# A change to a kernel

A Trainium2 kernel in raw Bass. Each change is traced through the code before it is run; then its result is given, and at the end why.

## The inputs

The reference program's inputs, by name, type and shape:

~~~text
x: float32 [16, 128, 256]
ctx_1024: float32 [16, 128, 256]
L0_xattn_w_q: float32 [256, 256]
L0_xattn_w_kv: float32 [256, 32]
L0_xattn_w_concat: float32 [256, 256]
L0_ffn_attn_nw: float32 [256]
L0_ffn_attn_nb: float32 [256]
L0_ffn_wg: float32 [256, 8]
L0_ffn_inter_w: float32 [8, 256, 1024]
L0_ffn_inter_b: float32 [8, 1024]
L0_ffn_output_w: float32 [8, 1024, 256]
L0_ffn_output_b: float32 [8, 256]
L0_ffn_res_inter_w: float32 [256, 1024]
L0_ffn_res_inter_b: float32 [1024]
L0_ffn_res_output_w: float32 [1024, 256]
L0_ffn_res_output_b: float32 [256]
L0_ffn_res_coef: float32 [256, 2]
~~~

## The kernel

This version passes the check below. Parts that the changes do not touch are left out, as marked.

~~~python
import concourse.bass as bass
from concourse import mybir
from contextlib import ExitStack
def xattn_moe_ffn_kernel(nc, x, ctx, w_q, w_kv, w_c, nw, nb, wg, inter_w, inter_b, output_w, output_b,
                         res_inter_w, res_inter_b, res_output_w, res_output_b, res_coef, out):
    f32 = mybir.dt.float32
    f32r = mybir.dt.float32r
    bf16 = mybir.dt.bfloat16
    f16 = mybir.dt.float16
    u32 = mybir.dt.uint32
    ALU = mybir.AluOpType
    ACT = mybir.ActivationFunctionType
    AX = mybir.AxisListType.X
    P = 128
    NBATCH, L, D = x.shape
    S = NBATCH * L
    DH = w_kv.shape[1] // 2
    NH = D // DH
    E, _, F = inter_w.shape
    KC = D // P
    FC = F // P
    T = 2
    UT = T * P
    U = S // UT
    CAP = -(-S // E)
    assert CAP == UT and L == P and KC == 2
    N = U + E
    REP = 6
    QPART = (0, 0, 0, 1, 1, 2)
    KPART = (0, 1, 2, 0, 1, 0)
    KS = REP * DH
    VW = 3 * DH + 1
    NG = E + 2
    SCALE = float(DH) ** -0.5
    ROW = D + 2
    R_RES, R_NW, R_NB = E * FC, E * FC + FC, E * FC + FC + KC
    NVEC = R_NB + KC
    x_v = x.rearrange("(u t) p d -> u p t d", t=T)
    ctx_v = ctx.rearrange("(u t) p d -> u p t d", t=T)
    out_v = out.rearrange("(b p) d -> b p d", p=P)
    dram_q = nc.dram_tensor("dram_q", [2, 3, D, UT], bf16).ap()
    disp = nc.dram_tensor("dispatched", [E * CAP + S, ROW], f32).ap()
    plan = [("small", 0), ("ln1", 0), ("wload", 0)]
    def front(u):
        return [("xn", u), ("tr", u), ("qkv", u), ("vt", u), ("stack", u)]
    def scores(u):
        return [("A", u, 0), ("A", u, 1), ("M", u)]
    def back(u):
        return [("B", u, 0), ("B", u, 1), ("PV", u, 0), ("PV", u, 1), ("oT", u), ("proj", u), ("ln2", u)]
    def gate(u):
        return [("cT", u), ("lg", u), ("lgT", u), ("loc", u)]
    def mlp(n):
        return [("up", n, c) for c in range(FC // 2)]
    def down(n):
        return [("down", n, t) for t in range(T)]
    def split(j):
        return [("wsplit", j)] + ([("wload", j + 1)] if j + 1 < 2 * E + 2 else [])
    def merge(main, extra):
        merged, done = [], 0
        for i, step in enumerate(main):
            merged.append(step)
            upto = (i + 1) * len(extra) // len(main)
            merged += extra[done:upto]
            done = upto
        return merged
    plan += front(0) + [("ln1", 1)] + scores(0) + front(1) + split(0) + split(1)
    for u in range(U):
        attention = back(u)
        if u + 1 < U:
            attention += scores(u + 1)
        attention += gate(u)
        if u + 2 < U:
            attention += front(u + 2)
        plan += merge(attention, (mlp(u - 1) if u >= 1 else []) + (down(u - 2) if u >= 2 else []))
    plan += split(2)
    for n in range(U - 1, N):
        if n >= U:
            plan += [("ein", n - U)]
        plan += merge(mlp(n), down(n - 1))
        if n - U + 1 < E:
            j = 2 * (n - U + 1) + 2
            plan += (split(j) if j > 2 else []) + split(j + 1)
    plan += down(N - 1)
    plan += [("end", 0)]
    with ExitStack() as ex:
        def sb(name, shape, dt, stack=ex):
            return stack.enter_context(nc.sbuf_tensor(name, shape, dt))
        ident = sb("ident", [P, P], f32)
        tri = sb("tri", [P, P], bf16)
        ones = sb("ones", [P, P], bf16)
        past = sb("past", [P, NBATCH], f32)
# ... lines 92 to 114 left out
        slot = sb("slot", [P, NBATCH], u32)
        core = sb("core", [P, 2, T, ROW], f32)
        t32 = sb("t32", [P, KC, UT], f32)
        xin_hi = sb("xin_hi", [P, 2, KC, UT], f32r)
        xin_lo = sb("xin_lo", [P, 2, KC, UT], f32r)
        h32 = sb("h32", [P, 2, 2, UT], f32)
        h_hi = sb("h_hi", [P, 2, FC, UT], f32r)
        h_lo = sb("h_lo", [P, 2, FC, UT], f32r)
        dtmp = sb("dtmp", [P, 2, D], f32)
        raw = sb("raw", [P, 2048], f32)
        w1r_hi = sb("w1r_hi", [P, KC, F], f32r)
        w1r_lo = sb("w1r_lo", [P, KC, F], f32r)
        w2r_hi = sb("w2r_hi", [P, FC, D], f32r)
        w2r_lo = sb("w2r_lo", [P, FC, D], f32r)
        wg_raw = sb("wg_raw", [P, KC, NG], f32)
        wg_hi = sb("wg_hi", [P, KC, NG], f32r)
        wg_lo = sb("wg_lo", [P, KC, NG], f32r)
        lgs = sb("lgs", [NG, UT], f32)
        gmax = sb("gmax", [P, T, 2], f32)
# ... lines 134 to 138 left out
        before = sb("before", [P, T, E], bf16)
# ... lines 140 to 151 left out
        xn = sb("xn", [P, T, D], f32, att)
# ... lines 153 to 176 left out
        p_hi = sb("p_hi", [P, 2, NH, P], f16, att)
        p_lo = sb("p_lo", [P, 2, NH, P], f16, att)
        p32 = sb("p32", [P, 2, 4, P], f32, att)
        o_sum = sb("o_sum", [P, NH, DH], f32, att)
        o_rec = sb("o_rec", [P, NH], f32, att)
        o_rows = sb("o_rows", [P, T, D], f32, att)
        oT_hi = sb("oT_hi", [P, KC, UT], f32r, att)
        oT_lo = sb("oT_lo", [P, KC, UT], f32r, att)
        att.close()
        w1e_hi = sb("w1e_hi", [P, KC, F], f32r)
        w1e_lo = sb("w1e_lo", [P, KC, F], f32r)
        w2e_hi = sb("w2e_hi", [P, FC, D], f32r)
        w2e_lo = sb("w2e_lo", [P, FC, D], f32r)
        drow = sb("drow", [P, 2, T, ROW], f32)
        rowid = sb("rowid", [P, 2, T], u32)
        accg = sb("accg", [P, 2, T, D], f32)
        yrow = sb("yrow", [P, 2, D], f32)
        W1 = [(w1r_hi, w1r_lo), (w1e_hi, w1e_lo)]
        W2 = [(w2r_hi, w2r_lo), (w2e_hi, w2e_lo)]
        def wset(n):
            return 0 if n < U else (n - U + 1) % 2
        bank = [ex.enter_context(nc.psum_tensor(f"bank{i}", [P, 512], f32)) for i in range(4)]
        pv = ex.enter_context(nc.psum_tensor("pv", [P, NH, 64], f32))
        ubank = [ex.enter_context(nc.psum_tensor(f"ubank{i}", [P, 2, UT], f32)) for i in range(2)]
        mbank, sbank = bank[0:2], bank[2:4]
        sems = {}
        def sem(name):
            if name not in sems:
                sems[name] = ex.enter_context(nc.semaphore(name))
            return sems[name]
        FREED = {
# ... lines 208 to 216 left out
        USES = {"small": ["vec"], "tr": ["ctxT", "xT"], "qkv": ["q", "kv"], "vt": ["v"], "M": ["M"], "oT": ["oT"],
# ... lines 218 to 229 left out
        def _(sp):
            def small(_):
                sp.dma_start(xs[:, 0:T, :], x_v[0]).then_inc(sem("x_in0"), 16)
                sp.dma_start(ctxs[:, :, :], ctx_v[0]).then_inc(sem("ctx_in"), 16)
# ... lines 234 to 251 left out
                for b in range(E // 2):
                    sp.dma_start(disp[b * 2 * CAP:(b + 1) * 2 * CAP, :].rearrange("(t p) d -> p t d", p=P),
                                 zrow[:, :, :]).then_inc(sem("disp_zero"), 16)
                sp.dma_start(out[S:S + 2 * CAP, :].rearrange("(t p) d -> p t d", p=P), zrow[:, :, 0:D])\
                  .then_inc(sem("acc_out"), 16)
            def ctx_load(u):
                sp.wait_ge(sem("ctxT_done"), u)
                sp.dma_start(ctxs[:, :, :], ctx_v[u]).then_inc(sem("ctx_in"), 16)
            def wload(j):
                if j >= 1:
                    sp.wait_ge(sem("w_lo"), j)
                e = j // 2 - 1
                src1 = res_inter_w if j < 2 else inter_w[e]
                src2 = res_output_w if j < 2 else output_w[e]
                if j % 2 == 0:
                    sp.dma_start(raw[:, :].rearrange("p (k f) -> p k f", k=KC),
                                 src1.rearrange("(k p) f -> p k f", p=P)).then_inc(sem("raw_in"), 16)
                else:
                    sp.dma_start(raw[:, :].rearrange("p (c d) -> p c d", c=FC),
                                 src2.rearrange("(c p) d -> p c d", p=P)).then_inc(sem("raw_in"), 16)
            def stack(u):
                r = u % 2
                sp.wait_ge(sem("q_parts"), u + 1)
                if u >= 2:
                    sp.wait_ge(sem(f"stack_in{r}"), 12 * 16 * (u // 2))
                sp.dma_start(dram_q[r].rearrange("a (m p) t -> p a m t", p=P), qpart[:, :, :, :])\
                  .then_inc(sem("q_spill"), 16)
                sp.wait_ge(sem("k_parts"), u + 1)
                if u >= 2:
                    sp.wait_ge(sem("b_done"), 8 * (u - 1))
                for i, part in enumerate(KPART):
                    sp.dma_start(kstack[i * DH:(i + 1) * DH, r, :], kpart[:, part, :])\
                      .then_inc(sem(f"stack_in{r}"), 16)
                sp.wait_ge(sem("q_spill"), 16 * (u + 1))
                for i, part in enumerate(QPART):
                    sp.dma_start(qstack[i * DH:(i + 1) * DH, r, :, :],
                                 dram_q[r, part].rearrange("(h d) t -> d h t", d=DH))\
                      .then_inc(sem(f"stack_in{r}"), 16)
            def maxima(u):
                sp.wait_ge(sem("m_split"), u + 1)
                for b in range(T):
                    for part in range(2):
                        sp.dma_start(qstack[KS + part:KS + part + 1, u % 2, :, b * P:(b + 1) * P],
                                     nmax[b * NH:(b + 1) * NH, part, :]).then_inc(sem(f"m_in{u % 2}"), 16)
            def expert_in(e):
                if e == 0:
                    for r in range(2):
                        sp.wait_ge(sem(f"disp_in{r}"), 16 * T * U // 2)
                if e >= 2:
                    sp.wait_ge(sem("down_read"), T * (U + e - 1))
                sp.dma_start(outb[:, e % 2, :], output_b[e].partition_broadcast(P)).then_inc(sem(f"outb_in{e % 2}"), 16)
                sp.dma_start(drow[:, e % 2, :, :], disp[e * CAP:(e + 1) * CAP, :].rearrange("(t p) d -> p t d", p=P))\
                  .then_inc(sem(f"drow_in{e % 2}"), 16)
            def down(n, t):
                if n < U:
                    sp.wait_ge(sem("acc_ready"), T * n + t + 1)
                    sp.dma_start(out_v[T * n + t], xs[:, T * n + t, :]).then_inc(sem("acc_out"), 16)
            def end(_):
                sp.wait_ge(sem("acc_out"), 16 * (NBATCH + 1))
# ... lines 311 to 329 left out
        def _(pool):
            steps = [0]
            def own(ins):
                steps[0] += 1
                ins.then_inc(sem("pool_step"), 1)
                pool.wait_ge(sem("pool_step"), steps[0])
            def small(_):
                own(pool.memset(ident[:, :], 0.0))
                pool.affine_select(out=ident[:, :], in_=ident[:, :], compare_op=ALU.not_equal, fill=1.0, base=0,
# ... lines 339 to 354 left out
                pool.memset(zrow[:, :, D + 1], 0.0).then_inc(sem("zrow_ready"), 1)
            def ln1(part):
                a, b = (0, T) if part == 0 else (T, NBATCH)
                pool.wait_ge(sem("mhalf_ready"), 1)
                pool.wait_ge(sem("ln1_var"), part + 1)
                pool.tensor_tensor(rs1[:, a:b], va1[:, a:b], mhalf[:, a:b], ALU.pow).then_inc(sem("ln1_rs"), 1)
            def ln2(u):
                c = slice(T * u, T * u + T)
                pool.wait_ge(sem("ln2_var"), u + 1)
                own(pool.tensor_tensor(y1[:, c], va2[:, c], mhalf[:, c], ALU.pow))
                own(pool.tensor_tensor(ysq[:, c], y1[:, c], y1[:, c], ALU.mult))
                own(pool.tensor_tensor(ysq[:, c], ysq[:, c], mv2[:, c, 1], ALU.mult))
                own(pool.tensor_scalar(vr2[:, c], ysq[:, c], 1e-12, None, ALU.add))
                own(pool.tensor_tensor(y2[:, c], vr2[:, c], mhalf[:, c], ALU.pow))
                pool.tensor_scalar(oneplus[:, c], y1[:, c], 1.0, None, ALU.add).then_inc(sem("ln2_done"), 1)
                pool.tensor_tensor(mrs[:, c], y1[:, c], mv2[:, c, 0], ALU.mult).then_inc(sem("ln2_done"), 1)
                pool.tensor_tensor(cscale[:, c], y1[:, c], y2[:, c], ALU.mult).then_inc(sem("ln2_done"), 1)
            def wsplit(j):
                w = wset(0 if j < 2 else U + j // 2 - 1)
                hi, lo = (W1 if j % 2 == 0 else W2)[w]
                hi = hi[:, :, :].rearrange("p a b -> p (a b)")
                lo = lo[:, :, :].rearrange("p a b -> p (a b)")
                for q in range(4):
                    c = slice(512 * q, 512 * q + 512)
                    pool.wait_ge(sem("w_hi"), 4 * j + q + 1)
                    ins = pool.tensor_tensor(lo[:, c], raw[:, c], hi[:, c].bitcast(f32), ALU.subtract)
                ins.then_inc(sem("w_lo"), 1)
            def scatter(u):
                pool.wait_ge(sem("slot_ready"), u + 1)
                if u == 0:
                    pool.wait_ge(sem("disp_zero"), 16 * (E // 2))
                for t in range(T):
                    i = T * u + t
                    pool.indirect_dma_start(out=disp[:, :], in_=core[:, u % 2, t, :], in_offset=None,
                                            out_offset=bass.IndirectOffsetOnAxis(ap=slot[:, i:i + 1], axis=0))\
                        .then_inc(sem(f"disp_in{u % 2}"), 16)
            def expert_in(e):
                pool.wait_ge(sem("rowid_ready"), e + 1)
                if e == 0:
                    pool.wait_ge(sem("acc_out"), 16 * (NBATCH + 1))
                if e >= 2:
                    pool.wait_ge(sem("y_ready"), T * (e - 1))
                    for t in range(T):
                        pool.wait_ge(sem(f"y_out{t}"), 16 * (e - 1))
                for t in range(T):
                    pool.indirect_dma_start(out=accg[:, e % 2, t, :], in_=out[:, :], out_offset=None,
                                            in_offset=bass.IndirectOffsetOnAxis(ap=rowid[:, e % 2, t:t + 1], axis=0))\
                        .then_inc(sem(f"accg_in{e % 2}"), 16)
            def down(n, t):
                e = n - U
                if e < 0:
                    return
                pool.wait_ge(sem("y_ready"), T * e + t + 1)
                pool.indirect_dma_start(out=out[:, :], in_=yrow[:, t, :], in_offset=None,
                                        out_offset=bass.IndirectOffsetOnAxis(ap=rowid[:, e % 2, t:t + 1], axis=0))\
                    .then_inc(sem(f"y_out{t}"), 16)
            def end(_):
                for t in range(T):
                    pool.wait_ge(sem(f"y_out{t}"), 16 * E)
            for step in plan:
                kind, k = step[0], step[1:]
                if kind == "small":
                    small(*k)
                elif kind == "ln1":
                    ln1(*k)
                elif kind == "ln2":
                    ln2(*k)
                elif kind == "wsplit":
                    wsplit(*k)
                elif kind == "loc":
                    scatter(*k)
                elif kind == "ein":
                    expert_in(*k)
                elif kind == "down":
                    down(*k)
                elif kind == "end":
                    end(*k)
        @block.tensor
        def _(pe):
            def claim(*key):
                held_before = before_it[key]
                if held_before is not None:
                    name, value = FREED[held_before[0]]
                    pe.wait_ge(sem(name), value(*held_before[1:]))
                return mbank[place[key]]
            def transposes(dst, src, done):
                for kc in range(KC):
                    for t in range(T):
                        o = kc * UT + t * P
                        last = nc.tensor.transpose(dst[:, o:o + P], src[:, t, kc * P:(kc + 1) * P], ident[:, :])
                last.then_inc(sem(done), 1)
            def product3(dst, w_hi, w_lo, v_hi, v_lo):
                n = len(w_hi)
                for kc in range(n):
                    nc.tensor.matmul(dst, w_hi[kc], v_hi[kc], start=(kc == 0), stop=False)
                    nc.tensor.matmul(dst, w_hi[kc], v_lo[kc], start=False, stop=False)
                    last = nc.tensor.matmul(dst, w_lo[kc], v_hi[kc], start=False, stop=(kc == n - 1))
                return last
            def chunks(a, cols=slice(None)):
                return [a[:, kc, cols] for kc in range(KC)]
            def small(_):
                pe.wait_ge(sem("ident_ready"), 1)
                pe.wait_ge(sem("vec_in"), 64)
                b = claim("vec", 0)
                nc.tensor.transpose(b[:, 0:NVEC], vrow[0:NVEC, :], ident[0:NVEC, 0:NVEC]).then_inc(sem("vec_done"), 1)
            def tr(u):
                pe.wait_ge(sem("ctx_in"), 16 * (u + 1))
                transposes(claim("ctxT", u), ctxs, "ctxT_done")
                pe.wait_ge(sem("xn_ready"), u + 1)
                transposes(claim("xT", u), xn, "xT_done")
            def qkv(u):
                if u == 0:
                    pe.wait_ge(sem("smallw_lo"), 4)
                b = claim("q", u)
                pe.wait_ge(sem("x_split"), u + 1)
                for m in range(KC):
                    c = slice(m * P, (m + 1) * P)
# ... lines 472 to 474 left out
                b = claim("kv", u)
                pe.wait_ge(sem("ctx_split"), u + 1)
                product3(b[0:64, 0:UT], chunks(wkv_hi), chunks(wkv_lo), chunks(cT_hi), chunks(cT_lo))\
                    .then_inc(sem("kv_done"), 1)
            def vt(u):
                b = claim("v", u)
                pe.wait_ge(sem("vT_ready"), u + 1)
                for t in range(T):
                    last = nc.tensor.transpose(b[:, 32 * t:32 * t + 32], vT[32:64, t * P:(t + 1) * P],
                                               ident[32:64, 32:64])
                last.then_inc(sem("v_done"), 1)
            def score_max(u, b):
                r = u % 2
                if b == 0:
                    pe.wait_ge(sem(f"stack_in{r}"), 12 * 16 * (u // 2 + 1))
                for g in range(4):
                    i = 8 * u + 4 * b + g
                    s_free(i, u, "A")
                    for h in range(4):
                        last = nc.tensor.matmul(s_bank(i, u, "A")[:, h * P:(h + 1) * P],
                                                qstack[0:KS, r, 4 * g + h, b * P:(b + 1) * P],
                                                kstack[0:KS, r, b * P:(b + 1) * P], start=True, stop=True)
                    last.then_inc(sem("a_done"), 1)
            def s_bank(i, u, kind):
                return sbank[i % 2]
            def s_free(i, u, kind):
                prev = s_prev[(kind, i)]
                if prev is not None:
                    pe.wait_ge(sem("a_read" if prev[0] == "A" else "b_exp"), prev[1] + 1)
            def max_rows(u):
                b = claim("M", u)
                pe.wait_ge(sem("a_read"), 8 * (u + 1))
                nc.tensor.transpose(b[0:T * NH, 0:P], smax[:, :], ident[:, :]).then_inc(sem("m_done"), 1)
            def scores_T(u, b):
                r = u % 2
                if b == 0:
                    pe.wait_ge(sem(f"m_in{r}"), 4 * 16 * (u // 2 + 1))
                for g in range(4):
                    i = 8 * u + 4 * b + g
                    s_free(i, u, "B")
                    nc.tensor.matmul(s_bank(i, u, "B")[:, :], kstack[:, r, b * P:(b + 1) * P],
                                     qstack[:, r, 4 * g:4 * g + 4, b * P:(b + 1) * P], start=True, stop=True)\
                        .then_inc(sem("b_done"), 1)
            def weigh(u, b):
                i = T * u + b
                pe.wait_ge(sem("v_parts"), u + 1)
                pe.wait_ge(sem("p_lo"), 4 * (i + 1))
                if i >= 1:
                    pe.wait_ge(sem("o_ready"), i)
                for h in range(NH):
                    nc.tensor.matmul(pv[:, h, 0:VW], p_hi[:, i % 2, h, :], vparts[:, u % 2, b, :],
                                     start=True, stop=False)
                    last = nc.tensor.matmul(pv[:, h, 0:VW], p_lo[:, i % 2, h, :], vparts[:, u % 2, b, :],
                                            start=False, stop=True)
                last.then_inc(sem("pv_done"), 1)
            def oT(u):
                b = claim("oT", u)
                pe.wait_ge(sem("o_ready"), T * (u + 1))
                transposes(b, o_rows, "oT_done")
            def proj(u):
                b = claim("proj", u)
                pe.wait_ge(sem("oT_split"), u + 1)
                for t in range(T):
                    c = slice(t * P, (t + 1) * P)
                    last = product3(b[:, t * D:(t + 1) * D], chunks(oT_hi, c), chunks(oT_lo, c),
                                    chunks(wc_hi), chunks(wc_lo))
                last.then_inc(sem("proj_done"), 1)
            def cT(u):
                b = claim("cT", u)
                pe.wait_ge(sem("core_ready"), u + 1)
                transposes(b, core[:, u % 2, :, 0:D], "cT_done")
            def lg(u):
                b = claim("lg", u)
                pe.wait_ge(sem("xin_lo"), u + 1)
                product3(b[0:NG, 0:UT], chunks(wg_hi), chunks(wg_lo), chunks(xin_hi[:, u % 2, :, :]),
                         chunks(xin_lo[:, u % 2, :, :])).then_inc(sem("lg_done"), 1)
            def lgT(u):
                b = claim("lgT", u)
                pe.wait_ge(sem("lg_copied"), u + 1)
                for t in range(T):
                    last = nc.tensor.transpose(b[:, t * NG:(t + 1) * NG], lgs[0:NG, t * P:(t + 1) * P],
                                               ident[0:NG, 0:NG])
                last.then_inc(sem("lgT_done"), 1)
            def loc(u):
                b = claim("loc", u)
                if u == 0:
                    pe.wait_ge(sem("route_const"), 6)
                pe.wait_ge(sem("onehot_ready"), u + 1)
                for t in range(T):
                    o = b[:, t * E:(t + 1) * E]
                    nc.tensor.matmul(o, tri[:, :], onehot[:, t, :], start=True, stop=False)
                    last = nc.tensor.matmul(o, ones[:, :], before[:, t, :], start=False, stop=True)
                last.then_inc(sem("loc_done"), 1)
            def ein(e):
                b = claim("cT", U + e)
                pe.wait_ge(sem(f"drow_in{e % 2}"), 16 * (e // 2 + 1))
                transposes(b, drow[:, e % 2, :, 0:D], "cT_done")
            def up(n, c2):
                i = (FC // 2) * n + c2
                w_hi, w_lo = W1[wset(n)]
                if c2 == 0:
                    pe.wait_ge(sem("xin_lo"), n + 1)
                    pe.wait_ge(sem("w_lo"), 1 if n < U else 2 * (n - U) + 3)
                if i >= 2:
                    pe.wait_ge(sem("gelu_done"), 2 * (i - 1))
                v_hi, v_lo = chunks(xin_hi[:, n % 2, :, :]), chunks(xin_lo[:, n % 2, :, :])
                for j in range(2):
                    c = slice((2 * c2 + j) * P, (2 * c2 + j + 1) * P)
                    last = product3(ubank[i % 2][:, j, :], chunks(w_hi, c), chunks(w_lo, c), v_hi, v_lo)
                last.then_inc(sem("up_done"), 1)
            def down(n, t):
                b = claim("down", n, t)
                w_hi, w_lo = W2[wset(n)]
                if t == 0:
                    pe.wait_ge(sem("h_lo"), (FC // 2) * (n + 1))
                    pe.wait_ge(sem("w_lo"), 2 if n < U else 2 * (n - U) + 4)
                c = slice(t * P, (t + 1) * P)
                product3(b[:, 0:D], [h_hi[:, n % 2, f, c] for f in range(FC)],
                         [h_lo[:, n % 2, f, c] for f in range(FC)],
                         [w_hi[:, f, :] for f in range(FC)], [w_lo[:, f, :] for f in range(FC)])\
                    .then_inc(sem("down_done"), 1)
            s_prev, s_order = {}, []
            for step in plan:
                if step[0] in ("A", "B"):
                    for g in range(4):
# ... lines 600 to 609 left out
        def _(act):
            def copy(dst, src, scale=1.0):
                return nc.scalar.activation(dst, src, ACT.Copy, scale=scale)
            def small(_):
                act.wait_ge(sem("small_in"), 16 * 6)
                act.wait_ge(sem("wkv_zero"), 1)
                for hi, rw in ((wq_hi, wq_raw), (wkv_hi, wkv_raw), (wc_hi, wc_raw), (wg_hi, wg_raw)):
                    copy(hi[:, :, :], rw[:, :, :]).then_inc(sem("smallw_hi"), 1)
            def tr(u):
                act.wait_ge(sem("ctxT_done"), u + 1)
                if u >= 1:
                    act.wait_ge(sem("kv_done"), u)
                copy(cT_hi[:, :, :], mbank[place[("ctxT", u)]][:, :].rearrange("p (k t) -> p k t", k=KC))\
                    .then_inc(sem("ctx_hi"), 1)
                act.wait_ge(sem("xT_done"), u + 1)
                copy(xT_hi[:, :, :], mbank[place[("xT", u)]][:, :].rearrange("p (k t) -> p k t", k=KC))\
                    .then_inc(sem("x_hi"), 1)
            def qkv(u):
                act.wait_ge(sem("q_done"), u + 1)
                if u >= 1:
# ... lines 630 to 636 left out
                b = mbank[place[("kv", u)]]
                copy(kpart[:, 0, :], b[0:DH, 0:UT]).then_inc(sem("k_hi"), 1)
                copy(vT[32:64, :], b[32:64, 0:UT]).then_inc(sem("vT_ready"), 1)
            def max_rows(u):
                act.wait_ge(sem("m_done"), u + 1)
                if u >= 1:
                    act.wait_ge(sem(f"m_in{(u - 1) % 2}"), 4 * 16 * ((u - 1) // 2 + 1))
                copy(nmax[:, 0, :], mbank[place[("M", u)]][0:T * NH, 0:P], -1.0).then_inc(sem("m_hi"), 1)
            def scores_T(u, b):
                i = T * u + b
# ... lines 647 to 657 left out
            def oT(u):
                act.wait_ge(sem("oT_done"), u + 1)
                if u >= 1:
                    act.wait_ge(sem("proj_done"), u)
                copy(oT_hi[:, :, :], mbank[place[("oT", u)]][:, :].rearrange("p (k t) -> p k t", k=KC))\
                    .then_inc(sem("oT_hi"), 1)
            def xin(n):
                act.wait_ge(sem("ao_t"), n + 1)
                if n >= 2:
                    act.wait_ge(sem("up_done"), (FC // 2) * (n - 1))
                    if n - 2 < U:
                        act.wait_ge(sem("lg_done"), n - 1)
                copy(xin_hi[:, n % 2, :, :], t32[:, :, :]).then_inc(sem("xin_hi"), 1)
            def lg(u):
                act.wait_ge(sem("lg_done"), u + 1)
                if u >= 1:
                    act.wait_ge(sem("lgT_done"), u)
                copy(lgs[:, :], mbank[place[("lg", u)]][0:NG, 0:UT]).then_inc(sem("lg_copied"), 1)
            def lgT(u):
                act.wait_ge(sem("gate_read"), u + 1)
                nc.scalar.activation(ge[:, :, :], gd[:, :, :], ACT.Exp).then_inc(sem("gate_exp"), 1)
            def wsplit(j):
                w = wset(0 if j < 2 else U + j // 2 - 1)
                hi = (W1 if j % 2 == 0 else W2)[w][0][:, :, :].rearrange("p a b -> p (a b)")
                act.wait_ge(sem("raw_in"), 16 * (j + 1))
                e = j // 2 - 1
                if e >= 0 and e % 2 == 0 and e < 2:
                    act.wait_ge(sem("lg_done"), U)
                    act.wait_ge(sem("x1_ready"), U)
                if e >= 0:
                    user = U - 1 if e == 1 else U + e - 2
                    if e >= 1:
                        act.wait_ge(sem("up_done"), (FC // 2) * (user + 1))
                        if j % 2 == 1:
                            act.wait_ge(sem("down_done"), T * (user + 1))
                for q in range(4):
                    copy(hi[:, 512 * q:512 * q + 512], raw[:, 512 * q:512 * q + 512]).then_inc(sem("w_hi"), 1)
            def up(n, c2):
                i = (FC // 2) * n + c2
                act.wait_ge(sem("up_done"), i + 1)
                if i >= 2:
                    act.wait_ge(sem("h_lo"), i - 1)
                if i == 0:
                    act.wait_ge(sem("vec_ready"), 1)
                for j in range(2):
                    col = (R_RES if n < U else (n - U) * FC) + 2 * c2 + j
                    nc.scalar.activation(h32[:, i % 2, j, :], ubank[i % 2][:, j, :], ACT.Gelu_apprx_tanh,
                                         bias=vecT[:, col:col + 1]).then_inc(sem("gelu_done"), 1)
                if n >= 2 and c2 == 0:
                    act.wait_ge(sem("down_done"), T * (n - 1))
                act.wait_ge(sem("gelu_done"), 2 * (i + 1))
                copy(h_hi[:, n % 2, 2 * c2:2 * c2 + 2, :], h32[:, i % 2, :, :]).then_inc(sem("h_hi"), 1)
            calls = {"small": small, "tr": tr, "qkv": qkv, "M": max_rows, "B": scores_T, "oT": oT, "cT": xin,
                     "ein": lambda e: xin(U + e), "lg": lg, "lgT": lgT, "wsplit": wsplit, "up": up}
# ... lines 712 to 715 left out
        def _(dve):
            V = nc.vector
            steps = [0]
            def own(ins):
                steps[0] += 1
                ins.then_inc(sem("dve_step"), 1)
                return steps[0]
            def after(n):
                dve.wait_ge(sem("dve_step"), n)
            def two(bank_):
                return bank_[:, :].rearrange("p (k t) -> p k t", k=KC)
            def small(_):
                V.memset(wkv_raw[:, :, DH:32], 0.0)
                V.memset(wkv_raw[:, :, 32 + DH:64], 0.0).then_inc(sem("wkv_zero"), 1)
                V.memset(vparts[:, :, :, 3 * DH:VW], 1.0).then_inc(sem("ones_ready"), 1)
                V.memset(kstack[KS:KS + 2, :, :], 1.0).then_inc(sem("ones_ready"), 1)
                dve.wait_ge(sem("vec_done"), 1)
                V.tensor_copy(vecT[:, :], mbank[place[("vec", 0)]][:, 0:NVEC]).then_inc(sem("vec_ready"), 1)
                for i, (hi, lo, rw) in enumerate(((wq_hi, wq_lo, wq_raw), (wkv_hi, wkv_lo, wkv_raw),
                                                  (wc_hi, wc_lo, wc_raw), (wg_hi, wg_lo, wg_raw))):
                    dve.wait_ge(sem("smallw_hi"), i + 1)
                    V.tensor_tensor(lo[:, :, :], rw[:, :, :], hi[:, :, :].bitcast(f32), ALU.subtract)\
                        .then_inc(sem("smallw_lo"), 1)
            def ln1(part):
                a, b = (0, T) if part == 0 else (T, NBATCH)
                if part == 0:
# ... lines 742 to 750 left out
                V.tensor_scalar(va1[:, a:b], mv1[:, a:b, 1], 1e-5, None, ALU.add).then_inc(sem("ln1_var"), 1)
            def norm_x(u):
                dve.wait_ge(sem("ln1_rs"), 1 if u == 0 else 2)
                if u >= 1:
                    dve.wait_ge(sem("xT_done"), u)
                for t in range(T):
                    i = T * u + t
                    ins = V.tensor_scalar(xn[:, t, :], xs[:, i, :], mv1[:, i, 0:1], rs1[:, i:i + 1],
                                          ALU.subtract, ALU.mult)
                ins.then_inc(sem("xn_ready"), 1)
            def tr(u):
                dve.wait_ge(sem("ctx_hi"), u + 1)
                V.tensor_tensor(cT_lo[:, :, :], two(mbank[place[("ctxT", u)]]), cT_hi[:, :, :].bitcast(f32),
                                ALU.subtract).then_inc(sem("ctx_split"), 1)
                dve.wait_ge(sem("x_hi"), u + 1)
                V.tensor_tensor(xT_lo[:, :, :], two(mbank[place[("xT", u)]]), xT_hi[:, :, :].bitcast(f32),
                                ALU.subtract).then_inc(sem("x_split"), 1)
            def qkv(u):
                dve.wait_ge(sem("q_hi"), u + 1)
                V.tensor_tensor(qres[:, :, :], two(mbank[place[("q", u)]]), qpart[:, 0, :, :], ALU.subtract)\
# ... lines 771 to 783 left out
            def vt(u):
                dve.wait_ge(sem("v_done"), u + 1)
                if u >= 2:
                    dve.wait_ge(sem("pv_done"), T * (u - 1))
                s = mbank[place[("v", u)]][:, 0:32 * T].rearrange("p (t d) -> p t d", t=T)[:, :, 0:DH]
                v = vparts[:, u % 2, :, :]
                after(own(V.tensor_copy(v[:, :, 0:DH], s)))
                V.tensor_tensor(vres[:, :, :], s, v[:, :, 0:DH], ALU.subtract).then_inc(sem("v_resid"), 1)
                dve.wait_ge(sem("v_resid"), u + 1)
                after(own(V.tensor_copy(v[:, :, DH:2 * DH], vres[:, :, :])))
                V.tensor_tensor(v[:, :, 2 * DH:3 * DH], vres[:, :, :], v[:, :, DH:2 * DH], ALU.subtract)\
                    .then_inc(sem("v_parts"), 1)
            def score_max(u, b):
                if u >= 1 and b == 0:
                    dve.wait_ge(sem("m_done"), u)
                for g in range(4):
                    i = 8 * u + 4 * b + g
                    dve.wait_ge(sem("a_done"), i + 1)
                    c = b * NH + 4 * g
                    V.reduce_max(smax[:, c:c + 4], sbank[i % 2][:, :].rearrange("p (h t) -> p h t", h=4), AX)\
                        .then_inc(sem("a_read"), 1)
            def max_rows(u):
                dve.wait_ge(sem("m_hi"), u + 1)
                V.scalar_tensor_tensor(out=nmax[:, 1, :], in0=mbank[place[("M", u)]][0:T * NH, 0:P], scalar=-1.0,
                                       in1=nmax[:, 0, :], op0=ALU.mult, op1=ALU.subtract).then_inc(sem("m_split"), 1)
            def scores_T(u, b):
                i = T * u + b
                for g in range(4):
                    k = 4 * i + g
                    dve.wait_ge(sem("b_exp"), k + 1)
                    V.tensor_tensor(p_lo[:, i % 2, 4 * g:4 * g + 4, :], p32[:, k % 2, :, :],
                                    p_hi[:, i % 2, 4 * g:4 * g + 4, :], ALU.subtract).then_inc(sem("p_lo"), 1)
            def weigh(u, b):
                i = T * u + b
                dve.wait_ge(sem("pv_done"), i + 1)
                if u >= 1 and b == 0:
                    dve.wait_ge(sem("oT_done"), u)
                V.reciprocal(o_rec[:, :], pv[:, :, VW - 1])
                n = own(V.tensor_reduce(o_sum[:, :, :], pv[:, :, 0:3 * DH].rearrange("p h (a d) -> p h d a", a=3),
                                        AX, ALU.add))
                after(n)
                V.tensor_tensor(o_rows[:, b, :].rearrange("p (h d) -> p h d", d=DH), o_sum[:, :, :],
                                o_rec[:, :].unsqueeze(2).broadcast_to([P, NH, DH]), ALU.mult)\
                    .then_inc(sem("o_ready"), 1)
            def oT(u):
                dve.wait_ge(sem("oT_hi"), u + 1)
                V.tensor_tensor(oT_lo[:, :, :], two(mbank[place[("oT", u)]]), oT_hi[:, :, :].bitcast(f32),
                                ALU.subtract).then_inc(sem("oT_split"), 1)
            def proj(u):
                c = slice(T * u, T * u + T)
                dve.wait_ge(sem("proj_done"), u + 1)
                V.tensor_tensor(xs[:, c, :], xs[:, c, :], mbank[place[("proj", u)]][:, :]
                                .rearrange("p (t d) -> p t d", t=T), ALU.add).then_inc(sem("x1_ready"), 1)
            def ln2(u):
                c = slice(T * u, T * u + T)
                dve.wait_ge(sem("x1_ready"), u + 1)
                for i in range(T * u, T * u + T):
                    n = own(V.bn_stats(stats[:, i, :], xs[:, i, :]))
                after(n)
                for i in range(T * u, T * u + T):
                    n = own(V.bn_aggr(mv2[:, i, :], stats[:, i, :]))
                after(n)
                V.tensor_scalar(va2[:, c], mv2[:, c, 1], 1e-5, None, ALU.add).then_inc(sem("ln2_var"), 1)
# ... lines 847 to 860 left out
            def xin(n):
                if n < U:
                    apply_ln2(n)
                dve.wait_ge(sem("cT_done"), n + 1)
                if n == 0:
                    dve.wait_ge(sem("vec_ready"), 1)
                if n >= U:
                    e = n - U
                    dve.wait_ge(sem(f"drow_in{e % 2}"), 16 * (e // 2 + 1))
                    if e >= 2:
                        dve.wait_ge(sem("y_out0"), 16 * (e - 1))
                        dve.wait_ge(sem("y_out1"), 16 * (e - 1))
                    V.tensor_copy(rowid[:, e % 2, :], drow[:, e % 2, :, D]).then_inc(sem("rowid_ready"), 1)
                for kc in range(KC):
                    ins = V.tensor_scalar(t32[:, kc, :], mbank[place[("cT", n)]][:, kc * UT:(kc + 1) * UT],
                                          vecT[:, R_NW + kc:R_NW + kc + 1], vecT[:, R_NB + kc:R_NB + kc + 1],
                                          ALU.mult, ALU.add)
                ins.then_inc(sem("ao_t"), 1)
                dve.wait_ge(sem("xin_hi"), n + 1)
                V.tensor_tensor(xin_lo[:, n % 2, :, :], t32[:, :, :], xin_hi[:, n % 2, :, :].bitcast(f32),
                                ALU.subtract).then_inc(sem("xin_lo"), 1)
            def gate(u):
                if u == 0:
# ... lines 884 to 889 left out
                V.tensor_tensor(gd[:, :, E:NG], L3[:, :, E:NG], gmax[:, :, 1:2].broadcast_to([P, T, 2]),
                                ALU.subtract).then_inc(sem("gate_read"), 1)
                dve.wait_ge(sem("gate_read"), u + 1)
                after(own(V.scalar_tensor_tensor(out=gkey[:, :, :], in0=gd[:, :, 0:E], scalar=0.0, in1=desc[:, :, :],
# ... lines 894 to 910 left out
            def place_rows(u):
# ... lines 912 to 923 left out
                V.tensor_tensor(core[:, u % 2, :, D + 1], gw[:, :], gkeep[:, :], ALU.mult)\
                    .then_inc(sem("slot_ready"), 1)
            def down(n, t):
                dve.wait_ge(sem("down_done"), T * n + t + 1)
                b = mbank[place[("down", n, t)]][:, 0:D]
                if n < U:
                    i = T * n + t
                    if i == 0:
                        dve.wait_ge(sem("resb_in"), 16)
                        after(steps[0])
                    V.tensor_tensor(dtmp[:, t, :], b, resb[:, :], ALU.add).then_inc(sem("down_read"), 1)
                    dve.wait_ge(sem("down_read"), T * n + t + 1)
                    V.scalar_tensor_tensor(out=xs[:, i, :], in0=dtmp[:, t, :], scalar=coef0[:, i:i + 1],
                                           in1=xs[:, i, :], op0=ALU.mult, op1=ALU.add).then_inc(sem("acc_ready"), 1)
                else:
                    e = n - U
                    if t == 0:
                        dve.wait_ge(sem(f"outb_in{e % 2}"), 16 * (e // 2 + 1))
                        dve.wait_ge(sem(f"accg_in{e % 2}"), 16 * T * (e // 2 + 1))
                    V.tensor_tensor(dtmp[:, t, :], b, outb[:, e % 2, :], ALU.add).then_inc(sem("down_read"), 1)
                    dve.wait_ge(sem("down_read"), T * n + t + 1)
                    if e >= 1:
                        dve.wait_ge(sem(f"y_out{t}"), 16 * e)
                    V.scalar_tensor_tensor(out=yrow[:, t, :], in0=dtmp[:, t, :],
                                           scalar=drow[:, e % 2, t, D + 1:ROW], in1=accg[:, e % 2, t, :],
                                           op0=ALU.mult, op1=ALU.add).then_inc(sem("y_ready"), 1)
            def up(n, c2):
                i = (FC // 2) * n + c2
                dve.wait_ge(sem("h_hi"), i + 1)
                V.tensor_tensor(h_lo[:, n % 2, 2 * c2:2 * c2 + 2, :], h32[:, i % 2, :, :],
                                h_hi[:, n % 2, 2 * c2:2 * c2 + 2, :].bitcast(f32), ALU.subtract)\
                    .then_inc(sem("h_lo"), 1)
            calls = {"small": small, "up": up, "ln1": ln1, "xn": norm_x, "tr": tr, "qkv": qkv, "vt": vt, "A": score_max,
                     "M": max_rows, "B": scores_T, "PV": weigh, "oT": oT, "proj": proj, "ln2": ln2, "cT": xin,
                     "ein": lambda e: xin(U + e), "lgT": gate, "loc": place_rows, "down": down}
            for step in plan:
                if step[0] in calls:
                    calls[step[0]](*step[1:])
_INS = ['x', 'ctx_1024', 'L0_xattn_w_q', 'L0_xattn_w_kv', 'L0_xattn_w_concat', 'L0_ffn_attn_nw', 'L0_ffn_attn_nb',
        'L0_ffn_wg', 'L0_ffn_inter_w', 'L0_ffn_inter_b', 'L0_ffn_output_w', 'L0_ffn_output_b', 'L0_ffn_res_inter_w',
        'L0_ffn_res_inter_b', 'L0_ffn_res_output_w', 'L0_ffn_res_output_b', 'L0_ffn_res_coef']
def kernel(**inputs):
# ... lines 966 to 971 left out
    for name in _INS:
        a = _np.ascontiguousarray(inputs[name])
        arrays[f"in_{name}"] = a
        args.append(nc.dram_tensor(f"in_{name}", a.shape, _mybir.dt.from_np(a.dtype), kind="ExternalInput").ap())
    nb, l, d = inputs['x'].shape
    args.append(nc.dram_tensor("out_rows", (nb * l + 512, d), _mybir.dt.float32, kind="ExternalOutput").ap())
# ... lines 978 to 981 left out
~~~

## The check

Each version is built for the chip and then run in the instruction-level simulator with its race detector on. The run must end, and the outputs must be finite and agree with the reference within bounds. A version can fail by a data race, a semaphore race, a deadlock, NaN or inf, wrong values, a read of memory that it has not written, or a refusal by the build. The simulator fills memory that was never written with NaN and refuses most reads of bytes that still belong to an earlier tile. The race detector takes semaphore waits and drains, with what follows from them, as order. Queue order serves between TensorE's matmuls and transposes, except in the row-tile case below; on another engine it does not order a compute instruction's write after an earlier compute instruction's read, whatever the distance. It also counts as data races, when nothing orders them, two engines on one PSUM bank and 32-partition quadrant, reads included; two matmuls from different row tiles of one tiling mode into one bank and quadrant; and two Pool instructions in which different Q7 cores both read or both write the same 16 partitions, the cores being counted from each operand's start partition. A wait on an engine's compute instruction covers its earlier compute instructions. Most reads of SBUF or PSUM bytes last written under another tensor's name are refused, padding included.

## Change 1, to the kernel above

~~~diff
--- before.py
+++ after.py
@@ -40,7 +40,7 @@
     out_v = out.rearrange("(b p) d -> b p d", p=P)
     dram_q = nc.dram_tensor("dram_q", [2, 3, D, UT], bf16).ap()
     disp = nc.dram_tensor("dispatched", [E * CAP + S, ROW], f32).ap()
-    plan = [("small", 0), ("ln1", 0), ("wload", 0)]
+    plan = [("small", 0), ("ln1", 0), ("wload", 0), ("wload", 1)]
     def front(u):
         return [("xn", u), ("tr", u), ("qkv", u), ("vt", u), ("stack", u)]
     def scores(u):
@@ -54,7 +54,7 @@
     def down(n):
         return [("down", n, t) for t in range(T)]
     def split(j):
-        return [("wsplit", j)] + ([("wload", j + 1)] if j + 1 < 2 * E + 2 else [])
+        return [("wsplit", j)] + ([("wload", j + 2)] if j + 2 < 2 * E + 2 else [])
     def merge(main, extra):
         merged, done = [], 0
         for i, step in enumerate(main):
@@ -72,14 +72,19 @@
         if u + 2 < U:
             attention += front(u + 2)
         plan += merge(attention, (mlp(u - 1) if u >= 1 else []) + (down(u - 2) if u >= 2 else []))
-    plan += split(2)
-    for n in range(U - 1, N):
-        if n >= U:
-            plan += [("ein", n - U)]
-        plan += merge(mlp(n), down(n - 1))
-        if n - U + 1 < E:
-            j = 2 * (n - U + 1) + 2
-            plan += (split(j) if j > 2 else []) + split(j + 1)
+    plan += merge(mlp(U - 1), split(2) + split(3) + down(U - 2))
+    plan += [("ein", 0)] + split(4) + split(5)
+    for e in range(E):
+        nxt = [("ein", e + 1), ("gather", e + 1)] if e + 1 < E else []
+        j = 2 * (e + 2) + 2
+        new = (split(j), split(j + 1)) if e + 2 < E else ([], [])
+        up, low = mlp(U + e), down(U + e - 1)
+        if e == 0:
+            plan += low[:1] + up[:2] + low[1:] + [("gather", 0)] + up[2:] + nxt
+        else:
+            plan += up[:1] + new[0] + low[:1] + up[1:2] + low[1:] + new[1] + up[2:3] + nxt + up[3:]
+        if e == 0:
+            plan += new[0] + new[1]
     plan += down(N - 1)
     plan += [("end", 0)]
     with ExitStack() as ex:
@@ -121,7 +126,7 @@
         h_hi = sb("h_hi", [P, 2, FC, UT], f32r)
         h_lo = sb("h_lo", [P, 2, FC, UT], f32r)
         dtmp = sb("dtmp", [P, 2, D], f32)
-        raw = sb("raw", [P, 2048], f32)
+        raw = sb("raw", [P, 2, 2048], f32)
         w1r_hi = sb("w1r_hi", [P, KC, F], f32r)
         w1r_lo = sb("w1r_lo", [P, KC, F], f32r)
         w2r_hi = sb("w2r_hi", [P, FC, D], f32r)
@@ -183,18 +188,16 @@
         oT_hi = sb("oT_hi", [P, KC, UT], f32r, att)
         oT_lo = sb("oT_lo", [P, KC, UT], f32r, att)
         att.close()
-        w1e_hi = sb("w1e_hi", [P, KC, F], f32r)
-        w1e_lo = sb("w1e_lo", [P, KC, F], f32r)
-        w2e_hi = sb("w2e_hi", [P, FC, D], f32r)
-        w2e_lo = sb("w2e_lo", [P, FC, D], f32r)
+        W1 = [(w1r_hi, w1r_lo)] + [(sb(f"w1e{i}_hi", [P, KC, F], f32r), sb(f"w1e{i}_lo", [P, KC, F], f32r))
+                                   for i in range(2)]
+        W2 = [(w2r_hi, w2r_lo)] + [(sb(f"w2e{i}_hi", [P, FC, D], f32r), sb(f"w2e{i}_lo", [P, FC, D], f32r))
+                                   for i in range(2)]
         drow = sb("drow", [P, 2, T, ROW], f32)
         rowid = sb("rowid", [P, 2, T], u32)
         accg = sb("accg", [P, 2, T, D], f32)
         yrow = sb("yrow", [P, 2, D], f32)
-        W1 = [(w1r_hi, w1r_lo), (w1e_hi, w1e_lo)]
-        W2 = [(w2r_hi, w2r_lo), (w2e_hi, w2e_lo)]
         def wset(n):
-            return 0 if n < U else (n - U + 1) % 2
+            return 0 if n < U else (n - U + 1) % 3
         bank = [ex.enter_context(nc.psum_tensor(f"bank{i}", [P, 512], f32)) for i in range(4)]
         pv = ex.enter_context(nc.psum_tensor("pv", [P, NH, 64], f32))
         ubank = [ex.enter_context(nc.psum_tensor(f"ubank{i}", [P, 2, UT], f32)) for i in range(2)]
@@ -258,17 +261,18 @@
                 sp.wait_ge(sem("ctxT_done"), u)
                 sp.dma_start(ctxs[:, :, :], ctx_v[u]).then_inc(sem("ctx_in"), 16)
             def wload(j):
-                if j >= 1:
-                    sp.wait_ge(sem("w_lo"), j)
+                if j >= 2:
+                    sp.wait_ge(sem("w_lo"), 2 * (j - 1))
+                    sp.wait_ge(sem("w_lo2"), 2 * (j - 1))
                 e = j // 2 - 1
                 src1 = res_inter_w if j < 2 else inter_w[e]
                 src2 = res_output_w if j < 2 else output_w[e]
                 if j % 2 == 0:
-                    sp.dma_start(raw[:, :].rearrange("p (k f) -> p k f", k=KC),
-                                 src1.rearrange("(k p) f -> p k f", p=P)).then_inc(sem("raw_in"), 16)
+                    sp.dma_start(raw[:, j % 2, :].rearrange("p (k f) -> p k f", k=KC),
+                                 src1.rearrange("(k p) f -> p k f", p=P)).then_inc(sem(f"raw_in{j % 2}"), 16)
                 else:
-                    sp.dma_start(raw[:, :].rearrange("p (c d) -> p c d", c=FC),
-                                 src2.rearrange("(c p) d -> p c d", p=P)).then_inc(sem("raw_in"), 16)
+                    sp.dma_start(raw[:, j % 2, :].rearrange("p (c d) -> p c d", c=FC),
+                                 src2.rearrange("(c p) d -> p c d", p=P)).then_inc(sem(f"raw_in{j % 2}"), 16)
             def stack(u):
                 r = u % 2
                 sp.wait_ge(sem("q_parts"), u + 1)
@@ -298,7 +302,7 @@
                     for r in range(2):
                         sp.wait_ge(sem(f"disp_in{r}"), 16 * T * U // 2)
                 if e >= 2:
-                    sp.wait_ge(sem("down_read"), T * (U + e - 1))
+                    sp.wait_ge(sem("y_ready"), T * (e - 1))
                 sp.dma_start(outb[:, e % 2, :], output_b[e].partition_broadcast(P)).then_inc(sem(f"outb_in{e % 2}"), 16)
                 sp.dma_start(drow[:, e % 2, :, :], disp[e * CAP:(e + 1) * CAP, :].rearrange("(t p) d -> p t d", p=P))\
                   .then_inc(sem(f"drow_in{e % 2}"), 16)
@@ -374,11 +378,11 @@
                 hi, lo = (W1 if j % 2 == 0 else W2)[w]
                 hi = hi[:, :, :].rearrange("p a b -> p (a b)")
                 lo = lo[:, :, :].rearrange("p a b -> p (a b)")
-                for q in range(4):
+                for q in range(0, 4, 2):
                     c = slice(512 * q, 512 * q + 512)
                     pool.wait_ge(sem("w_hi"), 4 * j + q + 1)
-                    ins = pool.tensor_tensor(lo[:, c], raw[:, c], hi[:, c].bitcast(f32), ALU.subtract)
-                ins.then_inc(sem("w_lo"), 1)
+                    pool.tensor_tensor(lo[:, c], raw[:, j % 2, c], hi[:, c].bitcast(f32), ALU.subtract)\
+                        .then_inc(sem("w_lo"), 1)
             def scatter(u):
                 pool.wait_ge(sem("slot_ready"), u + 1)
                 if u == 0:
@@ -388,7 +392,7 @@
                     pool.indirect_dma_start(out=disp[:, :], in_=core[:, u % 2, t, :], in_offset=None,
                                             out_offset=bass.IndirectOffsetOnAxis(ap=slot[:, i:i + 1], axis=0))\
                         .then_inc(sem(f"disp_in{u % 2}"), 16)
-            def expert_in(e):
+            def gather(e):
                 pool.wait_ge(sem("rowid_ready"), e + 1)
                 if e == 0:
                     pool.wait_ge(sem("acc_out"), 16 * (NBATCH + 1))
@@ -423,8 +427,8 @@
                     wsplit(*k)
                 elif kind == "loc":
                     scatter(*k)
-                elif kind == "ein":
-                    expert_in(*k)
+                elif kind == "gather":
+                    gather(*k)
                 elif kind == "down":
                     down(*k)
                 elif kind == "end":
@@ -569,12 +573,15 @@
                 b = claim("cT", U + e)
                 pe.wait_ge(sem(f"drow_in{e % 2}"), 16 * (e // 2 + 1))
                 transposes(b, drow[:, e % 2, :, 0:D], "cT_done")
+            def weights_in(j):
+                pe.wait_ge(sem("w_lo"), 2 * (j + 1))
+                pe.wait_ge(sem("w_lo2"), 2 * (j + 1))
             def up(n, c2):
                 i = (FC // 2) * n + c2
                 w_hi, w_lo = W1[wset(n)]
                 if c2 == 0:
                     pe.wait_ge(sem("xin_lo"), n + 1)
-                    pe.wait_ge(sem("w_lo"), 1 if n < U else 2 * (n - U) + 3)
+                    weights_in(0 if n < U else 2 * (n - U) + 2)
                 if i >= 2:
                     pe.wait_ge(sem("gelu_done"), 2 * (i - 1))
                 v_hi, v_lo = chunks(xin_hi[:, n % 2, :, :]), chunks(xin_lo[:, n % 2, :, :])
@@ -587,7 +594,7 @@
                 w_hi, w_lo = W2[wset(n)]
                 if t == 0:
                     pe.wait_ge(sem("h_lo"), (FC // 2) * (n + 1))
-                    pe.wait_ge(sem("w_lo"), 2 if n < U else 2 * (n - U) + 4)
+                    weights_in(1 if n < U else 2 * (n - U) + 3)
                 c = slice(t * P, (t + 1) * P)
                 product3(b[:, 0:D], [h_hi[:, n % 2, f, c] for f in range(FC)],
                          [h_lo[:, n % 2, f, c] for f in range(FC)],
@@ -679,19 +686,17 @@
             def wsplit(j):
                 w = wset(0 if j < 2 else U + j // 2 - 1)
                 hi = (W1 if j % 2 == 0 else W2)[w][0][:, :, :].rearrange("p a b -> p (a b)")
-                act.wait_ge(sem("raw_in"), 16 * (j + 1))
+                act.wait_ge(sem(f"raw_in{j % 2}"), 16 * (j // 2 + 1))
                 e = j // 2 - 1
-                if e >= 0 and e % 2 == 0 and e < 2:
-                    act.wait_ge(sem("lg_done"), U)
+                if 0 <= e < 2:
                     act.wait_ge(sem("x1_ready"), U)
-                if e >= 0:
-                    user = U - 1 if e == 1 else U + e - 2
-                    if e >= 1:
-                        act.wait_ge(sem("up_done"), (FC // 2) * (user + 1))
-                        if j % 2 == 1:
-                            act.wait_ge(sem("down_done"), T * (user + 1))
+                if e >= 2:
+                    user = U - 1 if e == 2 else U + e - 3
+                    act.wait_ge(sem("up_done"), (FC // 2) * (user + 1))
+                    if j % 2 == 1:
+                        act.wait_ge(sem("down_done"), T * (user + 1))
                 for q in range(4):
-                    copy(hi[:, 512 * q:512 * q + 512], raw[:, 512 * q:512 * q + 512]).then_inc(sem("w_hi"), 1)
+                    copy(hi[:, 512 * q:512 * q + 512], raw[:, j % 2, 512 * q:512 * q + 512]).then_inc(sem("w_hi"), 1)
             def up(n, c2):
                 i = (FC // 2) * n + c2
                 act.wait_ge(sem("up_done"), i + 1)
@@ -953,7 +958,17 @@
                 V.tensor_tensor(h_lo[:, n % 2, 2 * c2:2 * c2 + 2, :], h32[:, i % 2, :, :],
                                 h_hi[:, n % 2, 2 * c2:2 * c2 + 2, :].bitcast(f32), ALU.subtract)\
                     .then_inc(sem("h_lo"), 1)
-            calls = {"small": small, "up": up, "ln1": ln1, "xn": norm_x, "tr": tr, "qkv": qkv, "vt": vt, "A": score_max,
+            def wsplit(j):
+                w = wset(0 if j < 2 else U + j // 2 - 1)
+                hi, lo = (W1 if j % 2 == 0 else W2)[w]
+                hi = hi[:, :, :].rearrange("p a b -> p (a b)")
+                lo = lo[:, :, :].rearrange("p a b -> p (a b)")
+                for q in range(1, 4, 2):
+                    c = slice(512 * q, 512 * q + 512)
+                    dve.wait_ge(sem("w_hi"), 4 * j + q + 1)
+                    V.tensor_tensor(lo[:, c], raw[:, j % 2, c], hi[:, c].bitcast(f32), ALU.subtract)\
+                        .then_inc(sem("w_lo2"), 1)
+            calls = {"small": small, "wsplit": wsplit, "up": up, "ln1": ln1, "xn": norm_x, "tr": tr, "qkv": qkv, "vt": vt, "A": score_max,
                      "M": max_rows, "B": scores_T, "PV": weigh, "oT": oT, "proj": proj, "ln2": ln2, "cT": xin,
                      "ein": lambda e: xin(U + e), "lgT": gate, "loc": place_rows, "down": down}
             for step in plan:
~~~

### Trace

1. The diff, hunk by hunk.
 - Prologue plan: `("wload", 1)` is added; `split(j)` now emits `wload j+2`.
 - Tail plan: rewritten with `gather` steps. `ein` e+1 moves before the last up step of expert e (after it when e is 0), and splits run two experts ahead.
 - `raw` gains a two-slot axis. W1/W2 gain a third set, and `wset` uses modulo 3.
 - SP `wload`: waits on `w_lo` and `w_lo2`; semaphores become `raw_in0/1`.
 - SP `expert_in`: `down_read` becomes `y_ready`.
 - Pool: `wsplit` does q=0,2; `expert_in` becomes `gather`.
 - PE: `weights_in` waits on both semaphores.
 - ACT `wsplit`: `lg_done` wait dropped, users recomputed.
 - DVE: new `wsplit` for q=1,3.

2. Shapes. `assert` gives KC=2, so D=256; `raw` of 2048 gives F=1024 and FC=8. CAP=UT gives E=U. The trips below use E=U=4, with loads j=0..9.

3. Can a load overwrite a `raw` slot still being read? Load j reuses the slot of j-2 and waits for `w_lo` and `w_lo2` at 2(j-1). Pool increments twice per j (q=0,2), and DVE twice (q=1,3). For j=2 the value 2 means that all of split 0 is done; for j=9 the value 16 means that splits 0..7 are. Both counters follow `w_hi`, so the ACT reads are covered too, the q=3 copy included, since DVE waits for 4j+4.

4. Can `raw_in0` be met by the wrong load? ACT waits 16*(j//2+1). Load j+2 is issued only after split j, which comes after that ACT wait. Loads 0 and 1 fly together on different semaphores. No mixed count exists.

5. Are all four `lo` quarters written before PE reads? Pool writes columns 0..511 and 1024..1535, DVE 512..1023 and 1536..2047. `weights_in(j)` requires 2(j+1) on both semaphores: j=2 for up of expert 0 gives 6, j=9 for down of expert 3 gives 20. Totals at the end are 20 and 20. Inputs and output are full-partition SBUF, so the starts share a quadrant on DVE, and Pool touches no PSUM.

6. Set reuse. Experts 0,1,2,3 use sets 1,2,0,1. Expert 2 replaces the residual set: user U-1, so `up_done` 4U, and for j=7 `down_done` 2U. Expert 3 replaces expert 0: user U, so `up_done` 4(U+1) and `down_done` 2(U+1). `lo` writers follow `w_hi`, so the same waits protect them. DVE's and Pool's earlier reads of `hi` precede PE's use through `weights_in`.

7. Does dropping `lg_done >= U` expose the attention tensors under sets 1 and 2? ACT `wsplit(2)` is planned after the whole attention loop. ACT has by then run `lg(U-1)`, which itself waits `lg_done` at U, and `lgT(U-1)`, which waits `gate_read` at U. The removed wait is already met on that queue. `x1_ready` U follows `proj_done` U, which covers PE's reads of the attention tensors; DVE reached it after `oT_split` and the `p_lo` work. The DMAs of `qstack`, `kstack` and `nmax` are covered by PE's waits on `stack_in` and `m_in`. Some declarations are left out, and nothing is guessed about them.

8. Plan order around the tail. `merge(mlp(3), 6 extras)` gives up0, wsplit2, up1, wload4, wsplit3, up2, wload5, up3, down(2,0), down(2,1). Then ein0, wsplit4, wload6, wsplit5, wload7. Stage 0: down(3,0), up0, up1, down(3,1), gather0, up2, up3, ein1, gather1, wsplit6, wload8, wsplit7, wload9. Stage 1: up0, wsplit8, down(4,0), up1, down(4,1), wsplit9, up2, ein2, gather2, up3. Stages 2 and 3 have no splits; stage 2 has ein3 and gather3.

9. Does any wait point forward in that plan? wsplit8 needs load 8 and `up_done` 20, both earlier. wsplit9 needs `down_done` 10, supplied by down(4,1), which stands before it. gather0 needs all `acc_out`; its last store belongs to down(3,1), earlier. down(4,0) on DVE needs `accg_in0` 32 from gather0. SP's ein2 needs `y_ready` 2 from down(4,*). DVE's ein2 needs `y_out` 16 from Pool's down(4,*), earlier on Pool and not behind gather2. ein3 repeats this with 4 and 32 after down(5,*). No cycle appears; bank claims follow the same plan, with frees on earlier steps.

10. `drow`/`outb` reuse. Expert 2's load waits `y_ready` T*(e-1)=2, incremented by the instruction reading `drow[..., D+1]` for expert 0. This is later than the old `down_read` point, and it also covers `outb`, the transposes and the `rowid` copy.

11. `rowid` and `accg` reuse. `xin(U+2)` waits both `y_out` at 16, so scatter 0 has read `rowid`; gather 0's read is covered by DVE's `accg_in0` wait in down(4,0). gather2 waits `y_ready` 2 and `y_out` 16 before writing `accg[0]`. Count 32 on `accg_in0` is the full sum of both DMAs, and no later pair starts before it is consumed.

12. Does an early gather meet a scatter to `out`? gather e+1 can be in flight with scatter e, as the old order also allowed; scatter e-1 is fully awaited through `y_out` 16e. Token rows differ between experts. The filler row ids are set in left-out lines of `small`; the 2*CAP spare rows and the zero DMAs of 2*CAP rows would give adjacent experts different ones. The change does not widen this overlap.

13. Activation buffers. `xin(U+e+1)` writes the slot other than the one up(U+e) reads, after `up_done` for n-2. `t32`, rewritten by DVE, follows its own earlier read through `xin_lo`, `up_done`, `h_hi` and DVE's wait in `up`: at least up0..up2 lie between. `h_hi[n%2]` needs down(n-2), planned a stage before. `dtmp[t]` is covered by the intervening `down_read` wait in the other t.

14. Space. `raw` grows 8 KiB and the experts' region 32 KiB. The printed tensors come to about 109 KiB, `xs` included, before that region, and the region is 64 KiB plus about 10 KiB. With small left-out tensors that is below the roughly 208 KiB that the Trainium skill's SBUF page calls usable; the exact total cannot be formed.

15. Weighing. The riskiest new access is ACT's and DVE's write into sets 1 and 2 over attention bytes; `act.wait_ge(sem("x1_ready"), U)` with ACT's own earlier `lg` wait closes it. The new DVE share of `lo` is closed by `w_lo2` on both PE and SP. The remaining risk is space and unseen lines. The forecast is a pass.

Verdict before the run: it passes the check (chance of passing: 81 in 100).

### Result

The version passed the check.

## Why change 1 passed

A near version deadlocked:

~~~text
DeadlockException: Deadlock detected!
simulate(): machine quiescent with 13 timeline(s) still parked — deadlock:
  Core 0: SP waits for PL, PL waits for SP.
  Core 0: SP is stuck at I-319 (EventSemaphore, just before kernel.py:271): w_lo (Sem119) is 8 and must be >= 10. PL I-598 (TensorTensor, kernel.py:384) would add 1, but comes 4 instructions after I-592, where PL is stuck; 27 more instructions would add to it.
  Core 0: PL is stuck at I-592 (RegisterMove, just before kernel.py:404): acc_out (Sem108) is 240 and must be >= 272. SP I-325 (DMACopy, kernel.py:312) would add 16, but comes 4 instructions after I-319, where SP is stuck; 1 more instruction would add to it.
[cut]
~~~

From that version to this one:

~~~diff
--- before.py
+++ after.py
@@ -76,10 +76,10 @@
     plan += [("ein", 0)] + split(4) + split(5)
     for e in range(E):
-        nxt = [("ein", e + 1)] if e + 1 < E else []
+        nxt = [("ein", e + 1), ("gather", e + 1)] if e + 1 < E else []
         j = 2 * (e + 2) + 2
         new = (split(j), split(j + 1)) if e + 2 < E else ([], [])
         up, low = mlp(U + e), down(U + e - 1)
         if e == 0:
-            plan += low[:1] + up[:2] + low[1:] + up[2:] + nxt
+            plan += low[:1] + up[:2] + low[1:] + [("gather", 0)] + up[2:] + nxt
         else:
             plan += up[:1] + new[0] + low[:1] + up[1:2] + low[1:] + new[1] + up[2:3] + nxt + up[3:]
@@ -303,5 +303,5 @@
                         sp.wait_ge(sem(f"disp_in{r}"), 16 * T * U // 2)
                 if e >= 2:
-                    sp.wait_ge(sem("down_read"), T * (U + e - 1))
+                    sp.wait_ge(sem("y_ready"), T * (e - 1))
                 sp.dma_start(outb[:, e % 2, :], output_b[e].partition_broadcast(P)).then_inc(sem(f"outb_in{e % 2}"), 16)
                 sp.dma_start(drow[:, e % 2, :, :], disp[e * CAP:(e + 1) * CAP, :].rearrange("(t p) d -> p t d", p=P))\
@@ -393,5 +393,5 @@
                                             out_offset=bass.IndirectOffsetOnAxis(ap=slot[:, i:i + 1], axis=0))\
                         .then_inc(sem(f"disp_in{u % 2}"), 16)
-            def expert_in(e):
+            def gather(e):
                 pool.wait_ge(sem("rowid_ready"), e + 1)
                 if e == 0:
@@ -428,6 +428,6 @@
                 elif kind == "loc":
                     scatter(*k)
-                elif kind == "ein":
-                    expert_in(*k)
+                elif kind == "gather":
+                    gather(*k)
                 elif kind == "down":
                     down(*k)
~~~

The easiest place to break is Pool's wait for every store to `out` before it gathers. `pool.wait_ge(sem("acc_out"), 16 * (NBATCH + 1))` needs 272 in the message, so `NBATCH` is 16 and U and E are 8. The last two of those stores are SP's in `down(U-1, t)`.

The near version ran that wait in Pool's `ein` 0, which the plan puts before `split(4) + split(5)`. Pool stood at 240, two stores short. SP reaches those stores only after `wload` 6, which needs `w_lo` 2*(6-1) = 10. It stood at 8, because Pool's `wsplit` 4 lies behind the gather wait. That is the printed cycle.

Here `plan += low[:1] + up[:2] + low[1:] + [("gather", 0)] + up[2:] + nxt` puts the wait after `wsplit` 4 and 5 and after both `down` steps, so all it waits for precedes it. In the kernel before the change, no split lay between `ein` 0 and `down(U-1)`. The deciding rule comes from the code: a wait holds back everything later in that engine's plan. The message confirms it. The switch to `y_ready` serves the reuse of `drow`; that old wait in this order alone is not run.

On a chip. No chip run of this version is shown, and a pass in the simulator leaves that open.

The trace in hindsight. The forecast was right. Step 9 decided it: gather 0's last store is `down(U-1,1)`, earlier in the plan. Step 2's "E=U=4" was an assumption; the message's 272 gives 8 and 8. The sizes that follow from it are false as stated. Step 5, "Totals at the end are 20 and 20": j runs to 17, so 36 each. Step 8, "Stages 2 and 3 have no splits": `e + 2 < E` gives splits through stage 5. Step 14, "about 109 KiB": with `xs` at 16 KiB, about 117. The formulas behind steps 3, 6, 9 and 10 hold for the larger sizes. Step 12 rested on left-out row ids, steps 7 and 14 partly on left-out declarations. The pass settles the doubt about space for the build.

To carry over. When splits or loads are moved ahead in a plan shared by several engines, list each wait that an engine now meets before its own moved work, and check that the increments it needs do not lie behind that work on another queue.
